# A change to a kernel

A Trainium2 kernel in raw Bass. Each change is traced through the code before it is run; then its result is given, and at the end why.

## The inputs

From the reference program:

~~~python
kernel_name = 'mk_decoder_postln_d1_seqx_r4_8e2ea2'
~~~

The reference program's inputs, by name, type and shape:

~~~text
x: float32 [32, 256, 256]
ctx_1024: float32 [32, 77, 256]
L0_attn_w_qkv: float32 [256, 768]
L0_attn_b_qkv: float32 [768]
L0_attn_w_proj: float32 [256, 256]
L0_attn_b_proj: float32 [256]
L0_xattn_w_q: float32 [256, 1024]
L0_xattn_w_k: float32 [256, 1024]
L0_xattn_w_v: float32 [256, 1024]
L0_xattn_w_o: float32 [1024, 256]
L0_ffn_k0: bool [512, 1024]
L0_ffn_k1: bool [1024, 1024]
L0_ffn_k2: bool [1024, 256]
L0_ffn_s0: float32 []
L0_ffn_s1: float32 []
L0_ffn_s2: float32 []
~~~

## The kernel

This version passes the check below. Parts that the changes do not touch are left out, as marked.

~~~python
from contextlib import ExitStack
import concourse.bass as bass
from concourse import mybir
F32 = mybir.dt.float32
F32R = mybir.dt.float32r
F16 = mybir.dt.float16
BF16 = mybir.dt.bfloat16
U8 = mybir.dt.uint8
ALU = mybir.AluOpType
ACT = mybir.ActivationFunctionType
AX_X = mybir.AxisListType.X
P = 128
MASKED = -1e30
LOWEST = -3e38
EPS = 1e-5
def nth(i, per, k):
    return i * per + k
def decoder_layer(nc, x, ctx, w_qkv, b_qkv, w_proj, b_proj, w_q, w_k, w_v, w_o, k0, k1, k2, s0, s1, s2, out):
    B, S, D = x.shape
    SK = ctx.shape[1]
    H = 16
    HD = D // H
    XD = w_q.shape[1] // H
    F = k1.shape[0]
    KD = D // P
    TB = S // P
    NP = H // 2
    KX = w_q.shape[1] // P
    KF = F // P
    R1_SCALE = 1.0 / 16
    SELF_SCALE = float(HD) ** -0.5
    CROSS_SCALE = float(XD) ** -0.5
    L0_BANK = (1, 0, 1, 0)
    L1_BANK = (1, 0, 1, 0)
    ROW_M = 3 * HD
    KST = ROW_M + 1
    NQ = D // HD // 2
    with ExitStack() as stack:
        def sb(name, shape, dt):
            return stack.enter_context(nc.sbuf_tensor(name, shape, dt))
        def sem(name):
            return stack.enter_context(nc.semaphore(name))
# ... lines 43 to 48 left out
        wk = sb("wk", [P, KD, H * XD], F32)
        wv = sb("wv", [P, KD, H * XD], F32)
# ... lines 51 to 75 left out
        q_st = sb("q_st", [P, NP, S], F32R)
# ... lines 77 to 87 left out
        ct = sb("ct", [P, KD, SK + 1], F32)
# ... lines 89 to 99 left out
        r0_h = sb("r0_h", [P, KF, S], F16)
        r0_l = sb("r0_l", [P, KF, S], F16)
# ... lines 102 to 116 left out
        ps = stack.enter_context(nc.psum_tensor("ps", [P, 8, 512], F32))
# ... lines 118 to 134 left out
        pe_xt, pe_qk, pe_v, pe_x2t, pe_ct, pe_k2, pe_v2 = (sem("pe_" + n) for n in "xt qk v x2t ct k2 v2".split())
        pe_sq, pe_mt, pe_st, pe_pv, pe_pj, pe_x1t = (sem("pe_" + n) for n in "sq mt st pv pj x1t".split())
        pe_q2, pe_sq2, pe_mt2, pe_st2, pe_pv2, pe_iv, pe_wo = (
            sem("pe_" + n) for n in "q2 sq2 mt2 st2 pv2 iv wo".split())
        pe_z0, pe_z1, pe_z2 = (sem("pe_" + n) for n in "z0 z1 z2".split())
        a_xt, a_qk, a_x2t, a_ct, a_k2, a_v2, a_nm, a_p, a_o, a_oh, a_x1t, a_q2, a_nm2, a_p2, a_o2, a_ih, a_o2h, a_r0, a_r1, a_y3 = (
            sem("a_" + n) for n in "xt qk x2t ct k2 v2 nm p o oh x1t q2 nm2 p2 o2 ih o2h r0 r1 y3".split())
        d_xt, d_qk, d_v, d_x2t, d_k2, d_mx, d_rc, d_on, d_ol, d_y1, d_x1, d_x1t, d_q2, d_mx2, d_is, d_il = (
            sem("d_" + n) for n in "xt qk v x2t k2 mx rc on ol y1 x1 x1t q2 mx2 is il".split())
        d_o2, d_o2l, d_y2, d_x2, d_r0, d_r1, d_y3, d_out = (
            sem("d_" + n) for n in "o2 o2l y2 x2 r0 r1 y3 out".split())
# ... lines 146 to 154 left out
        def column_pieces(n, stage, dst):
            if n:
                return [(stage, dst[:])]
            pieces = [(stage[:, :, 2 * D:], dst[:, :, 2 * D:])]
            for kk in range(KD):
                for m in range(2 * KD):
                    src = stage[:, kk, (m // 2) * D:(m // 2 + 1) * D].rearrange("p (n e d) -> p e d n", e=2, d=HD)
                    pieces.append((src[:, m % 2], dst[:, kk, m * P:(m + 1) * P].rearrange("p (d n) -> p d n", n=NP)))
            return pieces
        qk_d = nc.dram_tensor("qk_scratch", [2, P, 2 * KD, S], F32, kind="Internal").ap()
# ... lines 165 to 176 left out
        def _(sp):
# ... lines 178 to 181 left out
            for m in range(2 * KD):
                src = b_qkv[(m // 2) * D:(m // 2 + 1) * D].rearrange("(p e d) -> e d p", e=2, d=HD)[m % 2]
                sp.dma_start(bias_qk[:, m:m + 1], src, allow_slow_non_contiguous=True).then_inc(small_in, 16)
            for b in range(TB):
                sp.dma_start(bias_v[:, b, :], b_qkv[2 * D:3 * D].partition_broadcast(P)).then_inc(small_in, 16)
# ... lines 187 to 191 left out
            sp.dma_start(kb1, k1.rearrange("(k p) n -> p k n", p=P)).then_inc(kb_in, 16)
            sp.dma_start(wk[:], w_k.rearrange("(k p) n -> p k n", p=P)).then_inc(wkv_in, 16)
            sp.dma_start(wv[:], w_v.rearrange("(k p) n -> p k n", p=P)).then_inc(wkv_in, 16)
            sp.wait_ge(w_low, 2)
            sp.dma_start(stage_q, w_q.rearrange("(k p) n -> p k n", p=P)).then_inc(w_in[2], 16)
# ... lines 197 to 199 left out
            def load(j):
                sp.wait_ge(pe_xt, nth(j, 1, 0))
                sp.wait_ge(g_xb, nth(j, 1, 0))
                sp.wait_ge(pe_ct, nth(j, 1, 0))
                sp.dma_start(x_in[:], x_rows[bass.ds(j * S, S), :].rearrange("(b p) d -> p b d", p=P))\
                  .then_inc(x_loaded, 16)
                sp.dma_start(c_in[:], ctx_rows[bass.ds(j * SK, SK), :]).then_inc(c_loaded, 16)
# ... lines 207 to 219 left out
            def stack_max(j):
                sp.wait_ge(a_nm, nth(j, 1, 1))
                sp.wait_ge(q_stacked, nth(j, 64, 64))
                for e in range(2):
                    sp.dma_start(q_st[64 * e + ROW_M:64 * e + ROW_M + 1, :, :].bitcast(F32),
                                 neg_max[e::2, :].bitcast(F32)).then_inc(max_stacked, 16)
            def attention(i, g, more=True):
                if more:
                    load(i + 1)
                for m in range(KD):
                    sp.wait_ge(a_o, nth(i, 2, m + 1))
                    for part, dst in ((1, s_c), (0, o_c)):
                        for e in range(2):
                            sp.dma_start(dst[64 * e:64 * e + 64, m, :], o_raw[part::2, 2 * m + e, :])\
                              .then_inc(o_packed[m], 16)
                if g is not None:
                    store(g)
                if more:
                    head_stacks(i + 1)
                    stack_max(i + 1)
            def store(f):
                sp.wait_ge(d_out, nth(f, 2, 2))
                sp.dma_start(out_rows[bass.ds(f * S, S), :].rearrange("(b p) d -> p b d", p=P), y3[:])\
                  .then_inc(stored, 16)
            head_stacks(0)
            stack_max(0)
            attention(0, None)
            attention(1, None)
            with sp.Fori(2, B - 1) as i:
                attention(i, i - 2)
            attention(B - 1, B - 3, more=False)
            store(B - 2)
            store(B - 1)
            sp.wait_ge(stored, 16 * B)
        @block.gpsimd
        def _(pool):
# ... lines 256 to 269 left out
            pool.wait_ge(const_pool, 9)
            for g in range(4):
                pool.memset(sum_col[:, g, g:g + 1], 1.0).then_inc(const_pool, 1)
            pool.memset(sum_col[:, 0, 4:32], 1.0).then_inc(const_pool, 1)
            pool.wait_ge(const_pool, 14)
            pool.wait_ge(small_in, 16 * 11)
            def biased(j):
                pool.wait_ge(x_loaded, nth(j, 16, 16))
                pool.tensor_tensor(xb[:], x_in[:], bias_p[:], ALU.add).then_inc(g_xb, 1)
            def attention(i, g, more=True):
                for n in range(NP):
                    pool.wait_ge(a_p, nth(i, NP, n + 1))
                    pool.sem_inc(passed_pool, 1)
                    diag = pr[:, n % 2, :, 0:2 * P].rearrange("p a (b q) -> p a b q", b=2)
                    pool.affine_select(out=diag, in_=diag, compare_op=ALU.is_ge, fill=0.0, base=0,
                                       pattern=[[0, 2], [0, 2], [1, P]], channel_multiplier=-1).then_inc(g_p, 1)
                    if n == 5 and g is not None:
                        inverse_deviation(2, g)
                inverse_deviation(0, i)
                if more:
                    biased(i + 1)
                inverse_deviation(1, i)
            def inverse_deviation(n, i):
                pool.wait_ge(d_ag[n], nth(i, 2, 2))
                pool.sem_inc(passed_pool, 1)
                pool.tensor_scalar(var_eps[:, n, :], mv[:, n, :, 1], EPS, None, ALU.add).then_inc(g_ve[n], 1)
                pool.wait_ge(g_ve[n], nth(i, 1, 1))
                pool.tensor_tensor(rstd[:, n, :], var_eps[:, n, :], minus_half[:], ALU.pow).then_inc(g_rs[n], 1)
            biased(0)
            attention(0, None)
            attention(1, None)
            with pool.Fori(2, B - 1) as i:
                attention(i, i - 2)
            attention(B - 1, B - 3, more=False)
            inverse_deviation(2, B - 2)
            inverse_deviation(2, B - 1)
        @block.scalar
        def _(act):
            for n, (stage, high_part, _) in enumerate(split):
                act.wait_ge(w_in[n], 16)
                pieces = column_pieces(n, stage, high_part)
                for src, dst in pieces:
                    last = act.activation(dst, src, ACT.Copy)
                last.then_inc(w_high, 1)
            act.wait_ge(small_in, 16 * 11)
            def relu(bank, r_h, pe_z, done, f, u):
                act.wait_ge(pe_z, nth(f, 4, u + 1))
                act.activation(r_h[:, 2 * u:2 * u + 2, :], ps[:, bank, :], ACT.Relu).then_inc(done, 1)
            def transposed_x(j):
                act.wait_ge(pe_xt, nth(j, 1, 1))
                act.activation(xt_h[:], ps[:, 4, :], ACT.Copy).then_inc(a_xt, 1)
                act.wait_ge(pe_ct, nth(j, 1, 1))
                act.activation(ct[:, :, 0:SK], ps[:, 5, 0:2 * P].rearrange("p (k t) -> p k t", k=2)[:, :, 0:SK],
                               ACT.Copy).then_inc(a_ct, 1)
            def queries_keys(j, u):
                act.wait_ge(pe_qk, nth(j, 2, u + 1))
                for m in (2 * u, 2 * u + 1):
                    act.activation(qk_h[:, m, :], ps[:, 6 + u, (m % 2) * S:(m % 2 + 1) * S], ACT.Identity,
                                   bias=bias_qk[:, m:m + 1]).then_inc(a_qk, 1)
            def cross_keys(j, n):
                act.wait_ge(pe_k2, nth(j, 2, n + 1))
                src = ps[:, 4 + n, :].rearrange("p (m t) -> p m t", m=4)
                for e in range(2):
                    act.activation(kbd_h[64 * e:64 * e + 64, 4 * n:4 * n + 4, e, 0:SK],
                                   src[64 * e:64 * e + 64, :, 0:SK], ACT.Copy).then_inc(a_k2, 1)
            def negated_max(j):
                act.wait_ge(pe_mt, nth(j, 1, 1))
                act.activation(neg_max[:], ps[0:H, 4, 0:S], ACT.Copy, scale=-1.0).then_inc(a_nm, 1)
            def cross_values(j):
                for n in range(2):
                    act.wait_ge(pe_v2, nth(j, 2, n + 1))
                    act.activation(v2[:, n * 512:(n + 1) * 512], ps[0:SK, n, :], ACT.Copy).then_inc(a_v2, 1)
            def residual(f, first_f):
                act.wait_ge(d_x2, nth(f, 2, 2))
                if not first_f:
                    act.wait_ge(stored, nth(f, 16, 0))
                act.activation(y3[:], x2[:], ACT.Copy).then_inc(a_y3, 1)
            def attention(i, first, f, first_f=False, more=True):
                for n in range(NP):
                    act.wait_ge(pe_st, nth(i, NP, n + 1))
                    if n >= 2:
                        act.wait_ge(pe_pv, nth(i, NP, n - 1))
                    b = 4 + 2 * (n % 2)
                    act.activation(pr[:, n % 2, :, :], ps[:, b:b + 2, P:512], ACT.Exp, scale=SELF_SCALE)\
                       .then_inc(a_p, 1)
                    if n == 4 and not first:
                        transposed_x2(f)
                    if n == 6 and not first:
                        relu(L0_BANK[0], r0_h, pe_z0, a_r0, f, 0)
                    if n == NP - 1 and more:
                        transposed_x(i + 1)
                    if n in (4, NP - 1):
                        m = n // 6
                        act.wait_ge(pe_pv, nth(i, NP, 4 * m + 4))
                        act.activation(o_raw[:, 2 * m:2 * m + 2, :], ps[:, 2 + m, :], ACT.Copy).then_inc(a_o, 1)
                if not first:
                    relu(L0_BANK[1], r0_h, pe_z0, a_r0, f, 1)
                act.wait_ge(d_on, nth(i, 2, 1))
                act.activation(o_h[:, 0, :], o_c[:, 0, :], ACT.Copy).then_inc(a_oh, 1)
                if not first:
                    relu(L0_BANK[2], r0_h, pe_z0, a_r0, f, 2)
                if more:
                    queries_keys(i + 1, 0)
                if not first:
                    relu(L0_BANK[3], r0_h, pe_z0, a_r0, f, 3)
                if more:
                    queries_keys(i + 1, 1)
                act.wait_ge(d_on, nth(i, 2, 2))
                act.activation(o_h[:, 1, :], o_c[:, 1, :], ACT.Copy).then_inc(a_oh, 1)
                if not first:
                    residual(f, first_f)
                    relu(L1_BANK[0], r1_h, pe_z1, a_r1, f, 0)
# ... lines 382 to 384 left out
                for u in range(4):
                    act.wait_ge(pe_q2, nth(i, 4, u + 1))
                    act.activation(q2_h[:, 2 * u:2 * u + 2, :], ps[:, 6 + u % 2, :], ACT.Copy).then_inc(a_q2, 1)
                    if u >= 2 and not first:
                        relu(L1_BANK[u], r1_h, pe_z1, a_r1, f, u)
                act.wait_ge(pe_mt2, nth(i, 1, 1))
# ... lines 391 to 393 left out
                for u in range(5):
                    if u < 4:
                        for e in range(2):
                            act.wait_ge(pe_st2, nth(i, 8, 2 * u + e + 1))
                            if u >= 2:
                                act.wait_ge(pe_pv2, nth(i, 4, u - 1))
                            act.activation(probs[0:SK, 2 * (u % 2) + e, :], ps[0:SK, 4 + 2 * (u % 2) + e, :],
                                           ACT.Exp, scale=CROSS_SCALE).then_inc(a_p2, 1)
                    if u >= 1:
                        act.wait_ge(pe_pv2, nth(i, 4, u))
                        act.activation(o2[:, 2 * u - 2:2 * u, :], ps[:, 2, :], ACT.Copy).then_inc(a_o2, 1)
                if more:
                    cross_keys(i + 1, 0)
                act.wait_ge(d_is, nth(i, 1, 1))
                act.activation(inv_h[:], inv_s, ACT.Copy).then_inc(a_ih, 1)
# ... lines 409 to 418 left out
            def transposed_x2(f):
                act.wait_ge(pe_x2t, nth(f, 1, 1))
                act.activation(x2t_h[:], ps[:, 0, :], ACT.Copy).then_inc(a_x2t, 1)
# ... lines 422 to 440 left out
        def _(dve):
# ... lines 442 to 459 left out
            def split_low(n):
                stage, high_part, low_part = split[n]
                dve.wait_ge(w_high, n + 1)
                for (src, dst), (_, top) in zip(column_pieces(n, stage, low_part), column_pieces(n, stage, high_part)):
                    last = dve.tensor_tensor(dst, src, top.bitcast(F32), ALU.subtract)
                last.then_inc(w_low, 1)
# ... lines 466 to 478 left out
            def layer_norm_stats(n, y, i):
                for b in range(TB):
                    dve.bn_stats(stats[:, n, b, :], y[:, b, :]).then_inc(d_bn[n], 1)
                for b in range(TB):
                    dve.wait_ge(d_bn[n], nth(i, 2, b + 1))
                    dve.sem_inc(passed_dve, 1)
                    dve.bn_aggr(mv[:, n, b, :], stats[:, n, b, :]).then_inc(d_ag[n], 1)
            def layer_norm_apply(n, dst, y, done, i):
                dve.wait_ge(g_rs[n], nth(i, 1, 1))
                for b in range(TB):
                    dve.tensor_scalar(dst[:, b, :], y[:, b, :], mv[:, n, b, 0:1], rstd[:, n, b:b + 1],
                                      ALU.subtract, ALU.mult).then_inc(done, 1)
            def relu_low(bank, r_h, r_l, high_done, done, f, u):
                dve.wait_ge(high_done, nth(f, 4, u + 1))
                dve.scalar_tensor_tensor(r_l[:, 2 * u:2 * u + 2, :], ps[:, bank, :].rearrange("p (a t) -> p a t", a=2),
                                         0.0, r_h[:, 2 * u:2 * u + 2, :], ALU.max, ALU.subtract).then_inc(done, 1)
            def self_max(i, h):
                dve.wait_ge(pe_sq, nth(i, H, h + 1))
                bank = h % 2
                for b, keys in enumerate((slice(0, P), slice(S, 2 * S))):
                    k = 2 * h + b
                    width = (b + 1) * P
                    if not (isinstance(i, int) and i == 0 and k < 4):
                        dve.wait_ge(d_mx, nth(i, 2 * H, k - 3))
                    dve.sem_inc(passed_dve, 1)
                    dve.tensor_tensor_reduce(out=junk[:, h % 2, b * P:b * P + width], in0=ps[:, bank, keys],
                                             in1=causal[:, b * P:b * P + width], scale=1.0, scalar=LOWEST,
                                             op0=ALU.add, op1=ALU.max, accum_out=row_max[:, b, h:h + 1])\
                       .then_inc(d_mx, 1)
            def transposed_x(j):
                dve.wait_ge(a_xt, nth(j, 1, 1))
                dve.tensor_tensor(xt_l[:].rearrange("p a b -> p (a b)"), ps[:, 4, :],
                                  xt_h[:].rearrange("p a b -> p (a b)").bitcast(F32), ALU.subtract).then_inc(d_xt, 1)
            def queries_keys(j, m):
                dve.wait_ge(a_qk, nth(j, 4, 2 * (m // 2) + 2))
                dve.scalar_tensor_tensor(qk_l[:, m, :], ps[:, 6 + m // 2, (m % 2) * S:(m % 2 + 1) * S],
                                         bias_qk[:, m:m + 1], qk_h[:, m, :].bitcast(F32),
                                         ALU.add, ALU.subtract).then_inc(d_qk, 1)
            def self_values(j):
                dve.wait_ge(pe_v, nth(j, 1, 1))
                dve.tensor_tensor(v[:, :, :, 0::2].rearrange("p b h d -> p (b h) d"),
                                  ps[:, 5, :].rearrange("p (m d) -> p m d", d=HD),
                                  bias_v[:].rearrange("p b (h d) -> p (b h) d", d=HD), ALU.add).then_inc(d_v, 1)
            def self_output(i, m):
                dve.wait_ge(o_packed[m], nth(i, 64, 64))
                dve.reciprocal(s_c[:, m, :], s_c[:, m, :]).then_inc(d_rc, 1)
                dve.wait_ge(d_rc, nth(i, 2, m + 1))
                dve.tensor_tensor(o_c[:, m, :], o_c[:, m, :], s_c[:, m, :], ALU.mult).then_inc(d_on, 1)
            def self_output_low(i, m):
                dve.wait_ge(a_oh, nth(i, 2, m + 1))
                dve.tensor_tensor(o_l[:, m, :], o_c[:, m, :], o_h[:, m, :].bitcast(F32), ALU.subtract).then_inc(d_ol, 1)
            def cross_keys(j, n):
                for e in range(2):
                    dve.wait_ge(a_k2, nth(j, 4, 2 * n + e + 1))
                    rows = slice(64 * e, 64 * e + 64)
                    dve.tensor_tensor(k2_l[rows, 4 * n:4 * n + 4, 0:SK],
                                      ps[:, 4 + n, :].rearrange("p (m t) -> p m t", m=4)[rows, :, 0:SK],
                                      kbd_h[rows, 4 * n:4 * n + 4, e, 0:SK].bitcast(F32), ALU.subtract)\
                       .then_inc(d_k2, 1)
            def attention(i, first, f, g, more=True):
                if not first:
                    layer_norm_apply(1, x2, x2, d_x2, f)
                if g is not None:
                    ffn_sum(g)
                if not first:
                    transposed_x2(f)
                if g is not None:
                    ffn_norm(g)
                if not first:
                    relu_low(L0_BANK[0], r0_h, r0_l, a_r0, d_r0, f, 0)
                if more:
                    transposed_x(i + 1)
                self_output(i, 0)
                self_output_low(i, 0)
                if not first:
                    for u in range(1, 4):
                        relu_low(L0_BANK[u], r0_h, r0_l, a_r0, d_r0, f, u)
                if more:
                    queries_keys(i + 1, 0)
                    queries_keys(i + 1, 1)
                self_output(i, 1)
                self_output_low(i, 1)
                if more:
                    queries_keys(i + 1, 2)
                    queries_keys(i + 1, 3)
# ... lines 564 to 568 left out
                layer_norm_stats(0, x1, i)
                if not first:
                    relu_low(L1_BANK[0], r1_h, r1_l, a_r1, d_r1, f, 0)
                layer_norm_apply(0, x1, x1, d_x1, i)
                if not first:
                    relu_low(L1_BANK[1], r1_h, r1_l, a_r1, d_r1, f, 1)
                dve.wait_ge(a_x1t, nth(i, 1, 1))
                dve.tensor_tensor(xt_l[:].rearrange("p a b -> p (a b)"), ps[:, 3, :],
                                  xt_h[:].rearrange("p a b -> p (a b)").bitcast(F32), ALU.subtract).then_inc(d_x1t, 1)
                for u in range(5):
# ... lines 579 to 583 left out
                    if u >= 1:
                        for t in (2 * u - 2, 2 * u - 1):
                            dve.wait_ge(pe_sq2, nth(i, KX, t + 1))
                            at = 64 * (t % 2) + t // 2
                            dve.tensor_reduce(row_max2[:, :, at:at + 33:32],
                                              ps[:, 4 + t % 2, :].rearrange("p (b e k) -> p b e k", b=2, e=2)[:, :, :, 0:SK],
                                              AX_X, ALU.max).then_inc(d_mx2, 1)
                    if u >= 3 and not first:
                        relu_low(L1_BANK[u - 1], r1_h, r1_l, a_r1, d_r1, f, u - 1)
                if more:
                    for h in range(H):
                        self_max(i + 1, h)
                dve.wait_ge(pe_pv2, nth(i, 4, 4))
                dve.reciprocal(inv_s, ps[:, 3, 0:S]).then_inc(d_is, 1)
                dve.wait_ge(a_ih, nth(i, 1, 1))
# ... lines 599 to 617 left out
            def transposed_x2(f):
                dve.wait_ge(a_x2t, nth(f, 1, 1))
                dve.tensor_tensor(x2t_l[:].rearrange("p a b -> p (a b)"), ps[:, 0, :],
                                  x2t_h[:].rearrange("p a b -> p (a b)"), ALU.subtract).then_inc(d_x2t, 1)
            def ffn_sum(f):
                dve.wait_ge(a_y3, nth(f, 1, 1))
                for b in range(TB):
                    dve.wait_ge(pe_z2, nth(f, 2, b + 1))
                    dve.scalar_tensor_tensor(y3[:, b, :], ps[:, b, 0:D], ffn_coef[:, 3:4], y3[:, b, :],
                                             ALU.mult, ALU.add).then_inc(d_y3, 1)
                dve.wait_ge(d_y3, nth(f, 2, 2))
                layer_norm_stats(2, y3, f)
            def ffn_norm(f):
                layer_norm_apply(2, y3, y3, d_out, f)
# ... lines 632 to 655 left out
        def _(pe):
# ... lines 657 to 660 left out
            pe.wait_ge(w_bin, 4)
            def transposes(src, bank, i, done):
                for kk in range(KD):
                    for b in range(TB):
                        last = pe.transpose(ps[:, bank, kk * S + b * P:kk * S + (b + 1) * P],
                                            src[:, b, kk * P:(kk + 1) * P], ident[:])
                last.then_inc(done, 1)
            def weights_by_tokens(dst, w_h, w_l, cols, a_h, a_l, low_ready=None):
                for n, (w, a) in enumerate(((w_h, a_h), (w_l, a_h), (w_h, a_l))):
                    if n == 2 and low_ready:
                        pe.wait_ge(*low_ready)
                    for kk in range(KD):
                        last = pe.matmul(dst, w[:, kk, cols], a[:, kk, :], start=kk == 0 and n == 0,
                                         stop=kk == KD - 1 and n == 2)
                return last
            def tokens_by_weights(dst, a_h, a_l, b, w_h, w_l, cols):
                rows = slice(b * P, (b + 1) * P)
                for n, (a, w) in enumerate(((a_h, w_h), (a_h, w_l), (a_l, w_h))):
                    for kk in range(KD):
                        last = pe.matmul(dst, a[:, kk, rows], w[:, kk, cols], start=kk == 0 and n == 0,
                                         stop=kk == KD - 1 and n == 2)
                return last
            def layer0(f, m):
                u = m // 2
                if m == 0:
                    pe.wait_ge(a_x2t, nth(f, 1, 1))
                if m >= 4 and m % 2 == 0:
                    pe.wait_ge(d_r0, nth(f, 4, u - 1))
                for half, x2t in enumerate((x2t_h, x2t_l)):
                    if m == 0 and half == 1:
                        pe.wait_ge(d_x2t, nth(f, 1, 1))
                    for kk in range(KD):
                        last = pe.matmul(ps[:, L0_BANK[u], (m % 2) * S:(m % 2 + 1) * S], w0[:, kk, m * P:(m + 1) * P],
                                         x2t[:, kk, :], start=half == 0 and kk == 0, stop=half == 1 and kk == KD - 1)
                if m % 2:
                    last.then_inc(pe_z0, 1)
            def layer1(f, q):
                m, part = q // 4, q % 4
                u = m // 2
                if q < 4:
                    pe.wait_ge(d_r0, nth(f, 4, max(q + 1, 3)))
                if q == 8:
                    pe.wait_ge(d_r0, nth(f, 4, 4))
                if q % 8 == 0 and u >= 2:
                    pe.wait_ge(d_r1, nth(f, 4, u - 1))
                for kk in (2 * part, 2 * part + 1):
                    dst = ps[:, L1_BANK[u], (m % 2) * S:(m % 2 + 1) * S]
                    pe.matmul(dst, w1[:, kk, m * P:(m + 1) * P], r0_h[:, kk, :], start=kk == 0, stop=False)
                    last = pe.matmul(dst, w1[:, kk, m * P:(m + 1) * P], r0_l[:, kk, :], start=False, stop=kk == KF - 1)
                if q % 8 == 7:
                    last.then_inc(pe_z1, 1)
            def layer2(f, b, blocks=range(KF)):
                if b == 0 and blocks[0] == 0:
                    pe.wait_ge(d_r1, nth(f, 4, 4))
                rows = slice(b * P, (b + 1) * P)
                for kk in blocks:
                    pe.matmul(ps[:, b, 0:D], r1_h[:, kk, rows], w2[:, kk, :], start=kk == 0, stop=False)
                    last = pe.matmul(ps[:, b, 0:D], r1_l[:, kk, rows], w2[:, kk, :], start=False, stop=kk == KF - 1)
                if kk == KF - 1:
                    last.then_inc(pe_z2, 1)
            def transposed_x2(f):
                pe.wait_ge(d_x2, nth(f, 2, 2))
                transposes(x2, 0, f, pe_x2t)
            def scores_by_query(i, h):
                if h >= 2:
                    pe.wait_ge(d_mx, nth(i, 2 * H, 2 * (h - 1)))
                rows = slice(64 * (h % 2), 64 * (h % 2) + ROW_M)
                for b in range(TB):
                    last = pe.matmul(ps[:, h % 2, b * S:(b + 1) * S], q_st[rows, h // 2, b * P:(b + 1) * P],
                                     k_st[rows, h // 2, :], start=True, stop=True)
                last.then_inc(pe_sq, 1)
            def scores_by_key(i, n):
                if n >= 2:
                    pe.wait_ge(a_p, nth(i, NP, n - 1))
                for e in range(2):
                    rows = slice(64 * e, 64 * e + KST)
                    for kb in (1, 0):
                        last = pe.matmul(ps[:, 4 + 2 * (n % 2) + e, (1 - kb) * S:(2 - kb) * S],
                                         k_st[rows, n, kb * P:(kb + 1) * P], q_st[rows, n, :], start=True, stop=True)
                last.then_inc(pe_st, 1)
            def values(i, n):
                pe.wait_ge(g_p, nth(i, NP, n + 1))
                for e in range(2):
                    h = 2 * n + e
                    g, j = h // 4, h % 4
                    c = (g % 2) * S
                    rows = slice(32 * j, 32 * j + 32)
                    pe.matmul(ps[rows, 2 + g // 2, c:c + S], v[:, 0, h, :], pr[:, n % 2, e, P:3 * P],
                              start=True, stop=False)
                    last = pe.matmul(ps[rows, 2 + g // 2, c + P:c + S], v[:, 1, h, :], pr[:, n % 2, e, 0:P],
                                     start=False, stop=True)
                last.then_inc(pe_pv, 1)
            def cross_scores_by_query(i, t):
                if t >= 2:
                    pe.wait_ge(d_mx2, nth(i, KX, t - 1))
                for b in range(TB):
                    last = pe.matmul(ps[:, 4 + t % 2, b * S:(b + 1) * S], q2_h[:, t, b * P:(b + 1) * P],
                                     kbd_h[:, t, :, :].rearrange("p e k -> p (e k)"), start=True, stop=True)
                last.then_inc(pe_sq2, 1)
            def cross_scores_by_key(i, u, between):
                if u >= 2:
                    pe.wait_ge(a_p2, nth(i, 8, 2 * u - 2))
                for e in range(2):
                    rows = slice(64 * e, 64 * e + 64)
                    for t in (2 * u, 2 * u + 1):
                        dst = ps[0:SK, 4 + 2 * (u % 2) + e, (t % 2) * S:(t % 2 + 1) * S]
                        pe.matmul(dst, kbd_h[:, t, e, 0:SK], q2_h[:, t, :], start=True, stop=False)
                        pe.matmul(dst, kbd_h[:, t, e, 0:SK], q2_l[:, t, :], start=False, stop=False)
                        pe.matmul(dst, k2_l[rows, t, 0:SK], q2_h[rows, t, :], start=False, stop=False)
                        last = pe.matmul(dst, head_row[:, t // 2, 2 * (t % 2) + e, 0:SK], neg_max2[:],
                                         start=False, stop=True)
                        if t % 2:
                            last.then_inc(pe_st2, 1)
                        between(4 * u + 2 * e + t % 2)
            def cross_values(i, u):
                pe.wait_ge(a_p2, nth(i, 8, 2 * u + 2))
                if u >= 1:
                    pe.wait_ge(a_o2, nth(i, 4, u))
                for t in (2 * u, 2 * u + 1):
                    for e in range(2):
                        p = probs[0:SK, 2 * (u % 2) + e, (t % 2) * S:(t % 2 + 1) * S]
                        pe.matmul(ps[64 * e:64 * e + 64, 2, (t % 2) * S:(t % 2 + 1) * S],
                                  v2[:, (2 * t + e) * XD:(2 * t + e + 1) * XD], p, start=True, stop=True)
                for t in (2 * u, 2 * u + 1):
                    for e in range(2):
                        p = probs[0:SK, 2 * (u % 2) + e, (t % 2) * S:(t % 2 + 1) * S]
                        j = (2 * t + e) % 4
                        last = pe.matmul(ps[32 * j:32 * j + 32, 3, 0:S], sum_col[:, u, :], p,
                                         start=u == 0, stop=u == 3)
                last.then_inc(pe_pv2, 1)
            def transposed_inputs(j):
                pe.wait_ge(x_loaded, nth(j, 16, 16))
                transposes(x_in, 4, j, pe_xt)
                pe.wait_ge(c_loaded, nth(j, 16, 16))
                for kk in range(KD):
                    last = pe.transpose(ps[:, 5, kk * P:kk * P + SK], c_in[:, kk * P:(kk + 1) * P],
                                        ident[0:SK, 0:SK])
                last.then_inc(pe_ct, 1)
            def queries_keys(j, u):
                for m in (2 * u, 2 * u + 1):
                    last = weights_by_tokens(ps[:, 6 + m // 2, (m % 2) * S:(m % 2 + 1) * S], wqkv_h, wqkv_l,
                                             slice(m * P, (m + 1) * P), xt_h, xt_l)
                    if m % 2:
                        last.then_inc(pe_qk, 1)
            def self_values(j):
                for b in range(TB):
                    last = tokens_by_weights(ps[:, 5, b * D:(b + 1) * D], xt_h, xt_l, b, wqkv_h, wqkv_l,
                                             slice(2 * D, 3 * D))
                last.then_inc(pe_v, 1)
            def spread_inverse(i, u):
                if u >= 2:
                    pe.wait_ge(d_o2, nth(i, 4, u - 1))
                for t in (2 * u, 2 * u + 1):
                    dst = ps[:, 2 + u % 2, (t % 2) * S:(t % 2 + 1) * S]
                    seam = (2 * t + 1) * (SK + 1)
                    pair = head_row[:].rearrange("p u j k -> p (u j k)")[:, seam - XD:seam + XD]
                    pe.matmul(dst, pair, inv_h[:], start=True, stop=False)
                    last = pe.matmul(dst, pair, inv_l[:], start=False, stop=True)
                last.then_inc(pe_iv, 1)
            def cross_keys(j, n):
                if n == 0:
                    pe.wait_ge(a_ct, nth(j, 1, 1))
                for m in range(4 * n, 4 * n + 4):
                    for kk in range(KD):
                        last = pe.matmul(ps[:, 4 + m // 4, (m % 4) * P:(m % 4) * P + SK], wk[:, kk, m * P:(m + 1) * P],
                                         ct[:, kk, 0:SK], start=kk == 0, stop=kk == KD - 1)
                    if m % 4 == 3:
                        last.then_inc(pe_k2, 1)
            def cross_values_of(j, n):
                for kk in range(KD):
                    last = pe.matmul(ps[0:SK, n, :], ct[:, kk, 0:SK], wv[:, kk, n * 512:(n + 1) * 512],
                                     start=kk == 0, stop=kk == KD - 1)
                last.then_inc(pe_v2, 1)
            def transposed_max(j):
                pe.wait_ge(d_k2, nth(j, 4, 2))
                for b in range(TB):
                    last = pe.transpose(ps[0:H, 4, b * P:(b + 1) * P], row_max[:, b, :], ident[:])
                last.then_inc(pe_mt, 1)
            def layer1_until(f, q0, q1):
                if f is not None:
                    for q in range(q0, q1):
                        layer1(f, q)
            Z_PJ, Z_LN, Z_XT = 6, 17, 20
            Z_Q2 = (20, 21, 24, 26, 29)
            def attention(i, f, g, more=True):
                pe.wait_ge(max_stacked, nth(i, 32, 32))
                pe.wait_ge(a_nm, nth(i, 1, 1))
                pe.wait_ge(d_k2, nth(i, 4, 4))
                pe.wait_ge(a_v2, nth(i, 2, 2))
                for n in range(NP + 1):
                    if n == 1 and f is not None:
                        pe.wait_ge(d_y2, nth(f, 1, 1))
                    if n < NP:
                        scores_by_key(i, n)
                    if n < 4 and g is not None:
                        layer2(g, n // 2, range(4 * (n % 2), 4 * (n % 2) + 4))
                    if n == 4 and f is not None:
                        if g is not None:
                            pe.wait_ge(d_y3, nth(g, 2, 1))
                        transposed_x2(f)
                        if g is not None:
                            pe.wait_ge(d_y3, nth(g, 2, 2))
                    if n >= 5 and f is not None:
                        layer0(f, n - 5)
                    if n == NP and more:
                        pe.wait_ge(a_p, nth(i, NP, NP - 1))
                        transposed_inputs(i + 1)
                    if n >= 1:
                        values(i, n - 1)
                if f is not None:
                    layer0(f, 4)
                    layer0(f, 5)
                if more:
                    pe.wait_ge(a_xt, nth(i + 1, 1, 1))
                    pe.wait_ge(d_xt, nth(i + 1, 1, 1))
                    queries_keys(i + 1, 0)
                if f is not None:
                    layer0(f, 6)
                    layer0(f, 7)
                if more:
                    queries_keys(i + 1, 1)
                    pe.wait_ge(a_ct, nth(i + 1, 1, 1))
                    self_values(i + 1)
                layer1_until(f, 0, Z_PJ)
                pe.wait_ge(a_oh, nth(i, 2, 2))
                pe.wait_ge(d_ol, nth(i, 2, 2))
                for b in range(TB):
                    last = tokens_by_weights(ps[:, 4, b * D:(b + 1) * D], o_h, o_l, b, wp_h, wp_l, slice(0, D))
                last.then_inc(pe_pj, 1)
                layer1_until(f, Z_PJ, Z_LN)
                pe.wait_ge(d_x1, nth(i, 2, 2))
                transposes(x1, 3, i, pe_x1t)
                layer1_until(f, Z_LN, Z_XT)
                pe.wait_ge(a_x1t, nth(i, 1, 1))
                if more:
                    pe.wait_ge(d_qk, nth(i + 1, 4, 4))
                    pe.wait_ge(d_v, nth(i + 1, 1, 1))
                for u in range(5):
# ... lines 899 to 902 left out
                            last = weights_by_tokens(ps[:, 6 + u % 2, (t % 2) * S:(t % 2 + 1) * S], wq_h, wq_l,
                                                     slice(t * P, (t + 1) * P), xt_h, xt_l,
                                                     (d_x1t, nth(i, 1, 1)) if t == 0 else None)
                        last.then_inc(pe_q2, 1)
                    if u >= 1:
                        layer1_until(f, Z_Q2[u - 1], Z_Q2[u])
                        pe.wait_ge(a_q2, nth(i, 4, u))
                        cross_scores_by_query(i, 2 * u - 2)
                        cross_scores_by_query(i, 2 * u - 1)
                layer1_until(f, Z_Q2[4], 4 * KF)
                pe.wait_ge(d_mx2, nth(i, KX, KX))
                for b in range(TB):
                    last = pe.transpose(ps[:, 2, b * P:(b + 1) * P], row_max2[:, b, :], ident[:])
                last.then_inc(pe_mt2, 1)
                pe.wait_ge(d_q2, nth(i, 4, 4))
                pe.wait_ge(a_nm2, nth(i, 1, 1))
                if f is not None:
                    pe.wait_ge(d_r1, nth(f, 4, 4))
                if more:
                    pe.wait_ge(q_stacked, nth(i + 1, 64, 64))
                    pe.wait_ge(k_stacked, nth(i + 1, 64, 64))
                def between(h):
                    if more:
                        scores_by_query(i + 1, h)
                for u in range(5):
                    if u < 4:
                        cross_scores_by_key(i, u, between)
                    if u == 4 and more:
                        cross_keys(i + 1, 0)
                    if u >= 1:
                        cross_values(i, u - 1)
                if more:
                    cross_keys(i + 1, 1)
                    pe.wait_ge(d_mx, nth(i + 1, 2 * H, 2 * H))
                    cross_values_of(i + 1, 0)
                pe.wait_ge(a_ih, nth(i, 1, 1))
                pe.wait_ge(d_il, nth(i, 1, 1))
                pe.wait_ge(a_o2, nth(i, 4, 4))
                spread_inverse(i, 0)
                spread_inverse(i, 1)
                if more:
                    cross_values_of(i + 1, 1)
                spread_inverse(i, 2)
                spread_inverse(i, 3)
                if more:
                    transposed_max(i + 1)
                for t in range(KX):
                    if t % 2 == 0:
                        pe.wait_ge(a_o2h, nth(i, 4, t // 2 + 1))
                    for n, (a, w) in enumerate(((high, wo_h), (high, wo_l), (low, wo_h))):
                        if t % 2 == 0 and n == 2:
                            pe.wait_ge(d_o2l, nth(i, 4, t // 2 + 1))
                        for b in range(TB):
                            last = pe.matmul(ps[:, 6 + b, 0:D], a[:, t, b * P:(b + 1) * P], w[:, t, :],
                                             start=t == 0 and n == 0, stop=t == KX - 1 and n == 2)
                last.then_inc(pe_wo, 1)
            transposed_inputs(0)
            pe.wait_ge(a_xt, 1)
            pe.wait_ge(d_xt, 1)
            queries_keys(0, 0)
            queries_keys(0, 1)
            pe.wait_ge(a_ct, 1)
            self_values(0)
            pe.wait_ge(d_v, 1)
            cross_keys(0, 0)
            cross_keys(0, 1)
            pe.wait_ge(q_stacked, 64)
            pe.wait_ge(k_stacked, 64)
            for h in range(H):
                scores_by_query(0, h)
            pe.wait_ge(d_mx, 2 * H)
            transposed_max(0)
            cross_values_of(0, 0)
            cross_values_of(0, 1)
            attention(0, None, None)
            attention(1, 0, None)
            with pe.Fori(2, B - 1) as i:
                attention(i, i - 1, i - 2)
            attention(B - 1, B - 2, B - 3, more=False)
            for b in range(TB):
                layer2(B - 2, b)
            pe.wait_ge(d_y3, nth(B - 2, 2, 1))
            transposed_x2(B - 1)
            pe.wait_ge(d_y3, nth(B - 2, 2, 2))
            for m in range(KF):
                layer0(B - 1, m)
            layer1_until(B - 1, 0, 4 * KF)
            for b in range(TB):
                layer2(B - 1, b)
_INS = ["x", "ctx_1024", "L0_attn_w_qkv", "L0_attn_b_qkv", "L0_attn_w_proj", "L0_attn_b_proj", "L0_xattn_w_q",
        "L0_xattn_w_k", "L0_xattn_w_v", "L0_xattn_w_o", "L0_ffn_k0", "L0_ffn_k1", "L0_ffn_k2", "L0_ffn_s0",
        "L0_ffn_s1", "L0_ffn_s2"]
def kernel(**inputs):
# ... lines 996 to 998 left out
    from concourse.bass_utils import run_bass_kernel_spmd as _run
    nc = _bacc.Bacc("TRN2", target_bir_lowering=False, num_devices=1)
    arrays, args = {}, []
    for name in _INS:
        a = _np.ascontiguousarray(inputs[name])
        arrays[f"in_{name}"] = a
        args.append(nc.dram_tensor(f"in_{name}", a.shape, _mybir.dt.from_np(a.dtype), kind="ExternalInput").ap())
    shape = tuple(inputs["x"].shape)
    args.append(nc.dram_tensor("out_0", shape, _mybir.dt.float32, kind="ExternalOutput").ap())
# ... lines 1008 to 1011 left out
~~~

## The check

Each version is built for the chip and then run in the instruction-level simulator with its race detector on. The run must end, and the outputs must be finite and agree with the reference within bounds. A version can fail by a data race, a semaphore race, a deadlock, NaN or inf, wrong values, a read of memory that it has not written, or a refusal by the build. The simulator fills memory that was never written with NaN and refuses most reads of bytes that still belong to an earlier tile.

## Change 1, to the kernel above

~~~diff
--- before.py
+++ after.py
@@ -276,19 +276,20 @@
             def biased(j):
                 pool.wait_ge(x_loaded, nth(j, 16, 16))
                 pool.tensor_tensor(xb[:], x_in[:], bias_p[:], ALU.add).then_inc(g_xb, 1)
-            def attention(i, g, more=True):
+            def attention(i, f, g, more=True):
                 for n in range(NP):
                     pool.wait_ge(a_p, nth(i, NP, n + 1))
                     pool.sem_inc(passed_pool, 1)
                     diag = pr[:, n % 2, :, 0:2 * P].rearrange("p a (b q) -> p a b q", b=2)
                     pool.affine_select(out=diag, in_=diag, compare_op=ALU.is_ge, fill=0.0, base=0,
                                        pattern=[[0, 2], [0, 2], [1, P]], channel_multiplier=-1).then_inc(g_p, 1)
-                    if n == 5 and g is not None:
+                    if n == 0 and f is not None:
+                        inverse_deviation(1, f)
+                    if n == 6 and g is not None:
                         inverse_deviation(2, g)
                 inverse_deviation(0, i)
                 if more:
                     biased(i + 1)
-                inverse_deviation(1, i)
             def inverse_deviation(n, i):
                 pool.wait_ge(d_ag[n], nth(i, 2, 2))
                 pool.sem_inc(passed_pool, 1)
@@ -296,11 +297,12 @@
                 pool.wait_ge(g_ve[n], nth(i, 1, 1))
                 pool.tensor_tensor(rstd[:, n, :], var_eps[:, n, :], minus_half[:], ALU.pow).then_inc(g_rs[n], 1)
             biased(0)
-            attention(0, None)
-            attention(1, None)
+            attention(0, None, None)
+            attention(1, 0, None)
             with pool.Fori(2, B - 1) as i:
-                attention(i, i - 2)
-            attention(B - 1, B - 3, more=False)
+                attention(i, i - 1, i - 2)
+            attention(B - 1, B - 2, B - 3, more=False)
+            inverse_deviation(1, B - 1)
             inverse_deviation(2, B - 2)
             inverse_deviation(2, B - 1)
         @block.scalar
@@ -358,8 +360,8 @@
                         relu(L0_BANK[0], r0_h, pe_z0, a_r0, f, 0)
                     if n == NP - 1 and more:
                         transposed_x(i + 1)
-                    if n in (4, NP - 1):
-                        m = n // 6
+                    if n in (5, NP - 1):
+                        m = n // (NP - 1)
                         act.wait_ge(pe_pv, nth(i, NP, 4 * m + 4))
                         act.activation(o_raw[:, 2 * m:2 * m + 2, :], ps[:, 2 + m, :], ACT.Copy).then_inc(a_o, 1)
                 if not first:
@@ -494,7 +496,7 @@
                                          0.0, r_h[:, 2 * u:2 * u + 2, :], ALU.max, ALU.subtract).then_inc(done, 1)
             def self_max(i, h):
                 dve.wait_ge(pe_sq, nth(i, H, h + 1))
-                bank = h % 2
+                bank = 1 - h % 2
                 for b, keys in enumerate((slice(0, P), slice(S, 2 * S))):
                     k = 2 * h + b
                     width = (b + 1) * P
@@ -548,10 +550,12 @@
                     relu_low(L0_BANK[0], r0_h, r0_l, a_r0, d_r0, f, 0)
                 if more:
                     transposed_x(i + 1)
+                if not first:
+                    relu_low(L0_BANK[1], r0_h, r0_l, a_r0, d_r0, f, 1)
                 self_output(i, 0)
                 self_output_low(i, 0)
                 if not first:
-                    for u in range(1, 4):
+                    for u in (2, 3):
                         relu_low(L0_BANK[u], r0_h, r0_l, a_r0, d_r0, f, u)
                 if more:
                     queries_keys(i + 1, 0)
@@ -726,7 +730,7 @@
                     pe.wait_ge(d_mx, nth(i, 2 * H, 2 * (h - 1)))
                 rows = slice(64 * (h % 2), 64 * (h % 2) + ROW_M)
                 for b in range(TB):
-                    last = pe.matmul(ps[:, h % 2, b * S:(b + 1) * S], q_st[rows, h // 2, b * P:(b + 1) * P],
+                    last = pe.matmul(ps[:, 1 - h % 2, b * S:(b + 1) * S], q_st[rows, h // 2, b * P:(b + 1) * P],
                                      k_st[rows, h // 2, :], start=True, stop=True)
                 last.then_inc(pe_sq, 1)
             def scores_by_key(i, n):
@@ -771,8 +775,9 @@
                                          start=False, stop=True)
                         if t % 2:
                             last.then_inc(pe_st2, 1)
-                        between(4 * u + 2 * e + t % 2)
-            def cross_values(i, u):
+                        if u <= 1 or (e, t % 2) != (1, 1):
+                            between()
+            def cross_values(i, u, between):
                 pe.wait_ge(a_p2, nth(i, 8, 2 * u + 2))
                 if u >= 1:
                     pe.wait_ge(a_o2, nth(i, 4, u))
@@ -781,13 +786,16 @@
                         p = probs[0:SK, 2 * (u % 2) + e, (t % 2) * S:(t % 2 + 1) * S]
                         pe.matmul(ps[64 * e:64 * e + 64, 2, (t % 2) * S:(t % 2 + 1) * S],
                                   v2[:, (2 * t + e) * XD:(2 * t + e + 1) * XD], p, start=True, stop=True)
+                        between()
                 for t in (2 * u, 2 * u + 1):
                     for e in range(2):
                         p = probs[0:SK, 2 * (u % 2) + e, (t % 2) * S:(t % 2 + 1) * S]
                         j = (2 * t + e) % 4
                         last = pe.matmul(ps[32 * j:32 * j + 32, 3, 0:S], sum_col[:, u, :], p,
                                          start=u == 0, stop=u == 3)
-                last.then_inc(pe_pv2, 1)
+                        if (t % 2, e) == (1, 1):
+                            last.then_inc(pe_pv2, 1)
+                        between()
             def transposed_inputs(j):
                 pe.wait_ge(x_loaded, nth(j, 16, 16))
                 transposes(x_in, 4, j, pe_xt)
@@ -817,20 +825,19 @@
                     pe.matmul(dst, pair, inv_h[:], start=True, stop=False)
                     last = pe.matmul(dst, pair, inv_l[:], start=False, stop=True)
                 last.then_inc(pe_iv, 1)
-            def cross_keys(j, n):
-                if n == 0:
+            def cross_keys(j, n, step):
+                if n == 0 and step == 0:
                     pe.wait_ge(a_ct, nth(j, 1, 1))
-                for m in range(4 * n, 4 * n + 4):
-                    for kk in range(KD):
-                        last = pe.matmul(ps[:, 4 + m // 4, (m % 4) * P:(m % 4) * P + SK], wk[:, kk, m * P:(m + 1) * P],
-                                         ct[:, kk, 0:SK], start=kk == 0, stop=kk == KD - 1)
-                    if m % 4 == 3:
-                        last.then_inc(pe_k2, 1)
-            def cross_values_of(j, n):
-                for kk in range(KD):
-                    last = pe.matmul(ps[0:SK, n, :], ct[:, kk, 0:SK], wv[:, kk, n * 512:(n + 1) * 512],
-                                     start=kk == 0, stop=kk == KD - 1)
-                last.then_inc(pe_v2, 1)
+                m, kk = 4 * n + step // 2, step % 2
+                last = pe.matmul(ps[:, 4 + n, (m % 4) * P:(m % 4) * P + SK], wk[:, kk, m * P:(m + 1) * P],
+                                 ct[:, kk, 0:SK], start=kk == 0, stop=kk == KD - 1)
+                if step == 7:
+                    last.then_inc(pe_k2, 1)
+            def cross_values_of(j, n, kk):
+                last = pe.matmul(ps[0:SK, n, :], ct[:, kk, 0:SK], wv[:, kk, n * 512:(n + 1) * 512],
+                                 start=kk == 0, stop=kk == KD - 1)
+                if kk == KD - 1:
+                    last.then_inc(pe_v2, 1)
             def transposed_max(j):
                 pe.wait_ge(d_k2, nth(j, 4, 2))
                 for b in range(TB):
@@ -841,7 +848,8 @@
                     for q in range(q0, q1):
                         layer1(f, q)
             Z_PJ, Z_LN, Z_XT = 6, 17, 20
-            Z_Q2 = (20, 21, 24, 26, 29)
+            Z_Q2 = (20, 21, 24, 26, 28)
+            Z_MT = 29
             def attention(i, f, g, more=True):
                 pe.wait_ge(max_stacked, nth(i, 32, 32))
                 pe.wait_ge(a_nm, nth(i, 1, 1))
@@ -909,39 +917,45 @@
                         pe.wait_ge(a_q2, nth(i, 4, u))
                         cross_scores_by_query(i, 2 * u - 2)
                         cross_scores_by_query(i, 2 * u - 1)
-                layer1_until(f, Z_Q2[4], 4 * KF)
+                layer1_until(f, Z_Q2[4], Z_MT)
                 pe.wait_ge(d_mx2, nth(i, KX, KX))
                 for b in range(TB):
                     last = pe.transpose(ps[:, 2, b * P:(b + 1) * P], row_max2[:, b, :], ident[:])
                 last.then_inc(pe_mt2, 1)
+                layer1_until(f, Z_MT, 4 * KF)
                 pe.wait_ge(d_q2, nth(i, 4, 4))
                 pe.wait_ge(a_nm2, nth(i, 1, 1))
-                if f is not None:
-                    pe.wait_ge(d_r1, nth(f, 4, 4))
                 if more:
                     pe.wait_ge(q_stacked, nth(i + 1, 64, 64))
                     pe.wait_ge(k_stacked, nth(i + 1, 64, 64))
-                def between(h):
+                heads = iter(range(H))
+                def between():
+                    h = next(heads)
+                    if h < 2 and f is not None:
+                        pe.wait_ge(d_r1, nth(f, 4, 3 + h))
                     if more:
                         scores_by_query(i + 1, h)
                 for u in range(5):
                     if u < 4:
                         cross_scores_by_key(i, u, between)
-                    if u == 4 and more:
-                        cross_keys(i + 1, 0)
-                    if u >= 1:
-                        cross_values(i, u - 1)
-                if more:
-                    cross_keys(i + 1, 1)
+                    if u in (1, 2):
+                        steps = iter(range(8))
+                        cross_values(i, u - 1, lambda: between() if next(steps) == 3 else None)
+                    if u in (3, 4):
+                        steps = iter(range(8))
+                        cross_values(i, u - 1, lambda: cross_keys(i + 1, u - 3, next(steps)) if more else None)
+                if more:
                     pe.wait_ge(d_mx, nth(i + 1, 2 * H, 2 * H))
-                    cross_values_of(i + 1, 0)
+                    cross_values_of(i + 1, 0, 0)
+                    cross_values_of(i + 1, 0, 1)
+                    cross_values_of(i + 1, 1, 0)
                 pe.wait_ge(a_ih, nth(i, 1, 1))
                 pe.wait_ge(d_il, nth(i, 1, 1))
                 pe.wait_ge(a_o2, nth(i, 4, 4))
                 spread_inverse(i, 0)
                 spread_inverse(i, 1)
                 if more:
-                    cross_values_of(i + 1, 1)
+                    cross_values_of(i + 1, 1, 1)
                 spread_inverse(i, 2)
                 spread_inverse(i, 3)
                 if more:
@@ -964,16 +978,17 @@
             pe.wait_ge(a_ct, 1)
             self_values(0)
             pe.wait_ge(d_v, 1)
-            cross_keys(0, 0)
-            cross_keys(0, 1)
+            for step in range(16):
+                cross_keys(0, step // 8, step % 8)
             pe.wait_ge(q_stacked, 64)
             pe.wait_ge(k_stacked, 64)
             for h in range(H):
                 scores_by_query(0, h)
             pe.wait_ge(d_mx, 2 * H)
             transposed_max(0)
-            cross_values_of(0, 0)
-            cross_values_of(0, 1)
+            for n in range(2):
+                for kk in range(KD):
+                    cross_values_of(0, n, kk)
             attention(0, None, None)
             attention(1, 0, None)
             with pe.Fori(2, B - 1) as i:
~~~

### Trace

1. The hunks, in order.
 - Pool: `attention` gains `f`. `inverse_deviation(1, ·)` moves from the end of attention(i) to after the n=0 select of attention(i+1). The n=2 norm moves from n==5 to n==6. Semaphores: `d_ag`, `g_ve`, `g_rs`, `passed_pool`.
 - Pool driver: new arguments, and `inverse_deviation(1, B - 1)` in the tail.
 - ACT: the first `o_raw` copy moves from n=4 to n=5, with `m = n // (NP - 1)`; it reads bank 2 and increments `a_o`.
 - DVE `self_max` and PE `scores_by_query`: bank becomes `1 - h % 2`.
 - DVE: `relu_low` u=1 moves before `self_output(i, 0)`.
 - PE: `between` gets no argument and is also called from `cross_values`; `pe_pv2` is incremented inside the loop.
 - PE: `cross_keys` and `cross_values_of` are cut into single matmuls (banks 4, 5 and 0, 1).
 - PE: `Z_Q2` ends at 28, `Z_MT` = 29, and layer 1's last pieces follow `pe_mt2`. The `d_r1` wait moves into `between`.
 - PE prologue: loops over the new steps.

2. Pool, norm 1. DVE starts attention(i+1) with `layer_norm_apply(1, x2, x2, d_x2, f)`, which waits `g_rs[1]` >= f+1. Can Pool reach it? Pool needs `a_p` for n=0, which needs `pe_st` for n=0. PE issues `scores_by_key(i, 0)` before `pe.wait_ge(d_y2, ...)` at n==1, and nothing there needs `d_x2`; that is first needed at n==4. `d_ag[1]` for f comes from the end of DVE's previous attention (partly left out, unchanged). No cycle. For i=1, f=0 the call is `attention(1, 0, None)`; loop trips use i-1; the last `attention` call gives B-2 and the tail B-1. Each index occurs once and in order, so `g_rs[1]` matches.

3. Does the move remove an ordering that `xb` needed? `biased(i + 1)` still follows `inverse_deviation(0, i)`, as before. `rstd[:, 1, :]` is rewritten only after `d_ag[1]` for f, later on DVE than the previous apply. The total of `passed_pool` increments is the same, only shifted; no printed line waits on it.

4. Pool, norm 2 at n==6. DVE sits in `ffn_norm(g)` until `a_p` n=6 has happened. The n=6 exponent needs `pe_st` 7 and `pe_pv` 5. PE at n=5 runs `layer0(f, 0)`, needing `a_x2t` and `d_x2t`; DVE gives `d_x2t` in `transposed_x2(f)`, before `ffn_norm(g)`. PE at n=4 needs `d_y3` for g, which is earlier still in `ffn_sum`. ACT's own relu 0 comes after the n=6 exponent. The first PE need of `d_r0` is `layer0(f, 4)`, after the n loop. There is no cycle.

5. ACT `o_raw`: 5//7=0 and 7//7=1, waits on `pe_pv` 4 and 8. Bank 2 receives values n=0..3 only, and values 4..7 go to bank 3. Two `a_o` increments per i remain, as SP expects.

6. DVE `relu_low` u=1 waits `a_r0` 2. ACT does that relu right after its n loop, before `act.wait_ge(d_on, ...)`. It needs `pe_z0` 2 from `layer0(f, 3)` at PE n=8, which waits on no `d_r0`. ACT's n=7 also needs `pe_xt`, `pe_ct` and `pe_pv` 8; PE supplies these at n=8 without DVE's self output. This closes.

7. Layer 1 split. PE: u=1 does q 20, u=2 does 21..23 (`pe_z1` 3), u=3 24..25, u=4 26..27, then 28, then waits `d_mx2` 8. Would this wait hang on q 31? ACT's u=3 does `a_q2` 4 first and only then relu 3, which waits `pe_z1` 4. DVE's u=4 does the reduces t=6,7 before `relu_low` 3. So `d_mx2` reaches 8 without q 31. PE then issues the transposes and q 29..31, ACT's relu 3 runs, and then `pe_mt2` is met. DVE lines 579-583 are left out; they are unchanged, and every ACT increment up to `a_q2` 4 is available. q 28 carries `start` for m=7 in bank 0. The transposes between go to bank 2, so the bits in bank 0 stay.

8. Bank swap. Layer 1 u=2 is in bank 1, u=3 in bank 0. The new h=0 writes bank 1 after `d_r1` 3 and h=1 writes bank 0 after `d_r1` 4; `relu_low` waits for `a_r1`, so ACT's read is covered too. DVE reads `1 - h % 2`, the same bank. For h>=2 the `d_mx` wait 2(h-1) covers head h-2, of the same parity. The banks agree.

9. What did the removed `d_r1` wait protect otherwise? `cross_scores_by_key(i, 0)` writes banks 4 and 5, whose readers are covered by `d_mx2` 8; banks 6 and 7 by `d_q2` 4; `cross_values` writes bank 2 after `a_nm2`. None of these is bank 0 or 1.

10. Count of heads. `cross_scores_by_key`: u=0,1 give 4 each (8), u=2,3 give 3 each (6). `cross_values` 0 and 1 give one each at step 3 (2). The total is 16, so `next(heads)` neither runs out nor drops a head. Order: h 0-3, 4-7, 8, 9-11, 12, 13-15. `cross_values` calls its callback 4+4=8 times, matching `range(8)`. With `more=False` the 16 calls still run, only waiting on `d_r1`.

11. `pe_pv2`: the condition `(t % 2, e) == (1, 1)` holds once per call, on the last sum matmul, so there is one increment. It comes before the callback; for u=0,1 the callback there does nothing.

12. `cross_keys` inside `cross_values(i, 2)` writes bank 4, last used by cross scores u=2, e=0. `cross_values` first waits `a_p2` 2*2+2=6, which covers both exponents of u=2. Banks 6 and 7 hold u=3. Inside `cross_values(i, 3)` n=1 writes bank 5, free by the same count. Is `kbd_h` overwritten too early? ACT's `cross_keys` waits `pe_k2` 1, and step 7 comes after all of `cross_scores_by_key(i, 3)` on PE. The Trainium skill states that matmuls start and complete in program order, so all reads of `kbd_h` are over. DVE's `k2_l` waits on `a_k2`, so it is later still.

13. Accumulation with interleaving. The sums in bank 3 hold groups open over u=0..3, each in its own 32-partition quadrant. The Trainium skill says `first_mm` clears only the bank and quadrants written. The inserted matmuls are in banks 0/1 or 4/5, so no open group is cleared. The kk=0 and kk=1 halves of a `cross_keys` column have only bank 2 or 3 matmuls between them.

14. `cross_values_of(i + 1, 1, 0)` now writes bank 1 before `spread_inverse`. `d_mx` 2H precedes it, so all heads in banks 0 and 1 are read. `spread_inverse` uses banks 2 and 3, so the half-finished group in bank 1 survives until (1, 1). `v2` is overwritten by ACT only after `pe_v2`, behind every `cross_values` on PE.

15. Prologue: steps 0..15 give n=0,1, m=0..7, `pe_k2` at steps 7 and 15; the two `pe_v2` increments stay. Indices match.

16. Circular waits in the cross loop: ACT's exponent u=2 needs `pe_pv2` 1 from `cross_values(0)`, issued at PE u=1. `cross_values(1)` needs `a_o2` 1, which ACT does after the u=1 exponents. The head waits need only DVE's `self_max`, reached after `relu_low` 3, whose inputs were all issued earlier. No cycle.

17. No fault was found. The riskiest new access is the write of bank 4 by `cross_keys` inside `cross_values(i, 2)`; it is closed by `pe.wait_ge(a_p2, nth(i, 8, 2 * u + 2))`. The next riskiest, h=0 in bank 1, is closed by `pe.wait_ge(d_r1, nth(f, 4, 3 + h))`. What remains is the left-out lines. The forecast is a pass.

Verdict before the run: it passes the check (chance of passing: 90 in 100).

### Result

The version passed the check.

## Why change 1 passed

A near version deadlocked:

~~~text
DeadlockException: Deadlock detected!
simulate(): machine quiescent with 29 timeline(s) still parked — deadlock:
  core 0 I-123: parked on SemWait { wait: SyncWait { sync_type: semaphore, id: 150, ant_name: Some("a_nm"), wait_mode: sem_ge_imm, wait_value: Some(2), wait_reg: None }, receive_overhead_ns: 0 }
  core 0 I-1428: parked on SemWait { wait: SyncWait { sync_type: semaphore, id: 128, ant_name: Some("pe_sq"), wait_mode: sem_ge_imm, wait_value: Some(32), wait_reg: None }, receive_overhead_ns: 11 }
[cut]
~~~

From that version to this one:

~~~diff
--- before.py
+++ after.py
@@ -776,5 +776,5 @@
                         if t % 2:
                             last.then_inc(pe_st2, 1)
-                        if u == 0 or (e, t % 2) != (1, 1):
+                        if u <= 1 or (e, t % 2) != (1, 1):
                             between()
             def cross_values(i, u, between):
~~~

The easiest break is the head count. `scores_by_query(i + 1, h)` now takes `h` from `heads = iter(range(H))`, and an unfinished iterator raises no error.

In this version, `if u <= 1 or (e, t % 2) != (1, 1):` gives 4 + 4 + 3 + 3 = 14 calls. The callback `between() if next(steps) == 3 else None` adds one in each of `cross_values` 0 and 1. That makes 16, which is H.

The near version's `u == 0` gives 4 + 3 + 3 + 3 + 2 = 15, so head 15 is never issued. After the prologue's 16 increments, `pe_sq` stops at 31 in the first attention. The message shows a wait for `pe_sq` 32, which is `nth(i, H, h + 1)` with i=1, h=15 in `self_max`. `d_mx` then stops at 62, while PE waits for `nth(i + 1, 2 * H, 2 * H)` = 64 before `transposed_max`. That PE wait is likely among the cut lines. So `pe_mt` and `a_nm` never reach 2, which matches the parked `a_nm` 2 wait.

The deciding rule comes from the code: each head that `self_max` waits for needs its own `pe_sq` increment.

The heads' banks are guarded separately: `pe.wait_ge(d_r1, nth(f, 4, 3 + h))` releases bank 1 for h=0 and bank 0 for h=1.

On a chip. No chip run of this version is shown, and a pass in the simulator leaves that open.

The trace in hindsight. The forecast was right. Step 10 decided it: 8 + 6 + 2 = 16 calls, in the order 0-3, 4-7, 8, 9-11, 12, 13-15, and this is the count that the near version misses by one. The closing step ranked the bank 4 write and the h=0 bank write as riskiest rather than this count, though the count had been closed. Step 2 rested partly on left-out lines for the end of DVE's attention (`d_ag[1]`). The pass settles, for the simulator, the open doubts about those lines and about the waits traced in steps 4, 6, 7 and 16.

To carry over. When a loop's work is handed out through an iterator by callbacks in several places, add up the calls over all trips and compare the sum with the number of increments that the consumer waits for, since in the near version the shortfall showed only as a wait that is never met.
